# A change to a kernel

A Trainium2 kernel in raw Bass. Each change is traced through the code before it is run; then its result is given, and at the end why.

## The inputs

From the reference program:

~~~python
kernel_name = 'mk_decoder_postln_d1_seqx_r8_a3f4e9'
~~~

The reference program's inputs, by name, type and shape:

~~~text
x: float32 [4, 256, 256]
ctx_2048: float32 [4, 256, 256]
L0_attn_Wq1: float32 [256, 128]
L0_attn_Wq2: float32 [128, 512]
L0_attn_Wk1: float32 [256, 128]
L0_attn_Wk2: float32 [128, 512]
L0_attn_Wv: float32 [256, 512]
L0_attn_Wo: float32 [512, 256]
L0_attn_norm_w: float32 [512]
L0_ffn_w_gate: float32 [1024, 256]
L0_ffn_w_up: float32 [1024, 256]
L0_ffn_w_down: float32 [256, 1024]
~~~

## The kernel

This version passes the check below. Parts that the changes do not touch are left out, as marked.

~~~python
from contextlib import ExitStack
import concourse.bass as bass
from concourse import mybir
F32 = mybir.dt.float32
F32R = mybir.dt.float32r
ALU = mybir.AluOpType
ACT = mybir.ActivationFunctionType
AX_X = mybir.AxisListType.X
P = 128
B = 4
T = 256
TT = T // P
E = 256
EC = E // P
HD = 128
C = 512
CC = C // P
H = 8
D = T // H
Q = P // D
HP = H // 2
F = 1024
FC = F // P
FP = FC // 2
RMS_EPS = 1e-6
LN_EPS = 1e-5
STACK = 3 * D
# ... lines 28 to 51 stand in the diff
        def sb(name, shape, dt=F32):
            return stack.enter_context(nc.sbuf_tensor(name, shape, dt))
        def sem(name):
            return stack.enter_context(nc.semaphore(name))
        def halves(name, shape):
            return sb(name + "_hi", shape, F32R), sb(name + "_lo", shape, F32R)
        w_low = halves("w_low", [P, 2, EC, HD])
        w_high = halves("w_high", [P, 2, C])
        w_v = halves("w_v", [P, EC, C])
        w_o = halves("w_o", [P, CC, E])
        w_gate = halves("w_gate", [P, EC, F])
        w_up = halves("w_up", [P, EC, F])
        w_down = halves("w_down", [P, FC, E])
        prob = sb("prob", [P, H, EC, E])
        raw = prob[:, :, :, :].rearrange("p (s h) c e -> p s (h c e)", s=4)
        normw = sb("normw", [P, CC])
        res_i = sb("res_i", [P, 2, TT, E])
        res = sb("res", [P, B, TT, E])
        xt_raw = sb("xt_raw", [P, 2, EC, T])
        xt = halves("xt", [P, 2, EC, T])
        low = halves("low", [P, 2, T])
        tan = sb("tan", [P, CC, T])
        dec = sb("dec", [P, CC, T])
# ... lines 75 to 79 left out
        x1_h = halves("x1_h", [P, TT, E])
        ctx_t = sb("ctx_t", [P, B, EC, T])
# ... lines 82 to 98 left out
        rms = sb("rms", [P, TT])
# ... lines 100 to 105 left out
        in_xt = [sem("in_xt0"), sem("in_xt1")]
        in_x = [sem("in_x0"), sem("in_x1")]
        in_ctx, in_ctxt = sem("in_ctx"), sem("in_ctxt")
        in_low, in_high, in_v, in_o, in_norm = (sem(n) for n in ("in_low", "in_high", "in_v", "in_o", "in_norm"))
        in_ffn = [sem(f"in_ffn{c}") for c in range(6)]
        low_w_hi, low_w_lo = sem("low_w_hi"), sem("low_w_lo")
        high_w_hi, high_w_lo = sem("high_w_hi"), sem("high_w_lo")
        v_w_hi, v_w_lo = sem("v_w_hi"), sem("v_w_lo")
        o_scaled, o_w_hi, o_w_lo = sem("o_scaled"), sem("o_w_hi"), sem("o_w_lo")
        ffn_w_hi, ffn_w_lo = sem("ffn_w_hi"), sem("ffn_w_lo")
        xt_hi, xt_lo = sem("xt_hi"), sem("xt_lo")
        consts, const_v = sem("consts"), sem("const_v")
        low_done, low_hi, low_lo = sem("low_done"), sem("low_hi"), sem("low_lo")
        value_done, decay_done, query_done = sem("value_done"), sem("decay_done"), sem("query_done")
        tan1, tan2, dec_done, kv_done = sem("tan1"), sem("tan2"), sem("dec_done"), sem("kv_done")
        state_done, qtan, silu_done, out_done = sem("state_done"), sem("qtan"), sem("silu_done"), sem("out_done")
        sq_done, o_hi, o_lo = sem("sq_done"), sem("o_hi"), sem("o_lo")
        squares_done, sq_turned, ms_done, rms_done = sem("squares_done"), sem("sq_turned"), sem("ms_done"), sem("rms_done")
        mixed_done = sem("mixed_done")
        added = [sem(f"added{n}") for n in range(3)]
        bn_done = [sem(f"bn_done{n}") for n in range(3)]
        mv_done = [sem(f"mv_done{n}") for n in range(3)]
        ve_done = [sem(f"ve_done{n}") for n in range(3)]
# ... lines 129 to 135 stand in the diff
        shifted_done, exp_done, sums_done, context_done = sem("shifted_done"), sem("exp_done"), sem("sums_done"), sem("context_done")
        sum_turned, inv_done, inv_spread, weighed = sem("sum_turned"), sem("inv_done"), sem("inv_spread"), sem("weighed")
        x_turned, x2_hi, x2_lo = sem("x_turned"), sem("x2_hi"), sem("x2_lo")
        hidden_done, gtan, gate_done, g_done = sem("hidden_done"), sem("gtan"), sem("gate_done"), sem("g_done")
        g_hi, g_lo, down_done = sem("g_hi"), sem("g_lo"), sem("down_done")
        stored = sem("stored")
        freed_by = {"value": kv_done, "decay": tan1, "query": silu_done, "scores": top_done,
# ... lines 143 to 154 stand in the diff
                    held[n % len(ring)] = step
                    n += 1
# ... lines 157 to 163 stand in the diff
        def _(sp):
            out_v = out.rearrange("b (t p) e -> b p t e", p=P)
            def load_xt(b):
                if b >= 2:
                    sp.wait_ge(xt_lo, b - 1)
                sp.dma_start(xt_raw[:, b % 2, :, :].rearrange("p c t -> p (c t)"), xT[b]).then_inc(in_xt[b % 2], 16)
            def load_x(b):
                if b >= 2:
                    sp.wait_ge(x_out, 16 * (b - 1))
                    sp.wait_ge(x1_lo, b - 1)
                sp.dma_start(res_i[:, b % 2, :, :].rearrange("p t e -> p (t e)"), x[b]).then_inc(in_x[b % 2], 16)
            def load_ctx(b):
                if b >= 1:
                    sp.wait_ge(ctx_lo, b)
                sp.dma_start(ctx_raw[:, :, :].rearrange("p t e -> p (t e)"), ctx[b]).then_inc(in_ctx, 16)
            def stack_rows(dst, parts, b, done):
                for n, src in enumerate(parts):
                    to = dst[n * D:(n + 1) * D, :, :].rearrange("p (j t) e -> p j (t e)", j=Q)
                    sp.dma_start(to.bitcast(F32), src[:, :, :].rearrange("p t e -> p (t e)").bitcast(F32)).then_inc(done, 16)
            def stack_ctx(b):
                sp.wait_ge(ctx_hi, b + 1)
                sp.wait_ge(ctx_lo, b + 1)
                if b >= 1:
                    sp.wait_ge(shifted_done, HP * b)
                stack_rows(c_stack, (ctx_h[0], ctx_h[1], ctx_h[0]), b, ctx_stacked)
            def stack_x(b):
                sp.wait_ge(x1_hi, b + 1)
                sp.wait_ge(x1_lo, b + 1)
                if b >= 1:
                    sp.wait_ge(shifted_done, HP * b)
                stack_rows(x_stack, (x1_h[0], x1_h[0], x1_h[1]), b, x_stacked)
            def move_x(b):
                sp.wait_ge(normed[0], b + 1)
# ... lines 197 to 203 stand in the diff
                    if b >= 1 and n == 0:
                        sp.wait_ge(shifted_done, HP * b)
                    row = x_stack[STACK + n:STACK + n + 1, :, :].rearrange("p h (c m) -> p (h c) m", c=EC)
                    sp.dma_start(row.bitcast(F32), neg[n][:, :].bitcast(F32)).then_inc(neg_stacked, 16)
            def load_ffn(c):
                slot = c % 4
                if c < 4:
                    sp.wait_ge([low_w_lo, high_w_lo, v_w_lo, o_w_lo][c], 1)
                else:
                    sp.wait_ge(ffn_w_lo, c - 3)
                sp.dma_start(raw[:, slot, :], w_ffn[:, c, :]).then_inc(in_ffn[c], 16)
# ... lines 215 to 256 stand in the diff
            def product(dst, weights, moving, terms, last=None):
                n = 0
                for term in terms:
                    for wn, xn in ((0, 0), (0, 1), (1, 0)):
                        ins = nc.tensor.matmul(dst, weights[wn](term), moving[xn](term),
                                               start=(n == 0), stop=(n == 3 * len(terms) - 1))
                        n += 1
                return ins
            def low_proj(b, i):
                ps = place["low", b, i]
                pe.wait_ge(low_w_hi, 1)
                pe.wait_ge(low_w_lo, 1)
                pe.wait_ge(xt_hi, b + 1)
                pe.wait_ge(xt_lo, b + 1)
                for w in range(2):
                    ins = product(ps[:, w * T:(w + 1) * T], [lambda c, h=h: w_low[h][:, w, c, :] for h in (0, 1)],
                                  [lambda c, h=h: xt[h][:, b % 2, c, :] for h in (0, 1)], range(EC))
                ins.then_inc(low_done, 1)
            def value_proj(b, i):
                ps = place["value", b, i]
                pe.wait_ge(v_w_hi, 1)
                pe.wait_ge(v_w_lo, 1)
                for cc in range(CC):
                    ins = product(ps[:, cc, :], [lambda c, h=h: w_v[h][:, c, cc * P:(cc + 1) * P] for h in (0, 1)],
                                  [lambda c, h=h: xt[h][:, b % 2, c, :] for h in (0, 1)], range(EC))
                ins.then_inc(value_done, 1)
            def high_proj(kind, b, i):
                ps = place[kind, b, i]
# ... lines 285 to 289 left out
                for cc in range(CC):
                    ins = product(ps[:, cc, :], [lambda c, h=h: w_high[h][:, w, cc * P:(cc + 1) * P] for h in (0, 1)],
                                  [lambda c, h=h: low[h][:, w, :] for h in (0, 1)], range(1))
                ins.then_inc(done, 1)
            def squares(b, i):
                ps = place["squares", b, i]
# ... lines 296 to 298 left out
                for cc in range(CC):
                    for j in range(Q):
                        ins = nc.tensor.matmul(ps[j * D:(j + 1) * D, 0:TT * D], ones[:, :], sq[:, cc, :, j, :],
                                               start=(cc == 0), stop=(cc == CC - 1))
                ins.then_inc(squares_done, 1)
            def mixed(b, i):
                ps = place["mixed", b, i]
# ... lines 306 to 327 left out
            def shifted(b, i):
                ps = place["shifted", b, i]
                pe.wait_ge(neg_stacked, 32 * (b + 1))
                for h in range(2):
                    for c in range(EC):
                        ins = nc.tensor.matmul(ps[:, 2 * h + c, :], c_stack[0:ROWS, 2 * i + h, c * P:(c + 1) * P],
                                               x_stack[0:ROWS, 2 * i + h, :], start=True, stop=True)
                ins.then_inc(shifted_done, 1)
            def sums(b, i):
                ps = place["sums", b, i]
                pe.wait_ge(exp_done, HP * (b + 1))
                for n in range(TT * EC):
                    t, c = n // EC, n % EC
                    for j in range(Q):
                        ins = nc.tensor.matmul(ps[j * D:(j + 1) * D, 0:E], pick[:, t, :], prob[:, TT * j + t, c, :],
                                               start=(n == 0), stop=(n == TT * EC - 1))
                ins.then_inc(sums_done, 1)
            def context(b, i):
                ps = place["context", b, i]
                if b == 0:
                    pe.wait_ge(in_ctxt, 16)
                for t in range(TT):
                    for c in range(EC):
                        for j in range(Q):
                            first = t * P + j * D
                            ins = nc.tensor.matmul(ps[j * D:(j + 1) * D, t * E:(t + 1) * E],
# ... lines 354 to 356 left out
            def turn_x(b, i):
                ps = place["turn_x", b, i]
                pe.wait_ge(normed[1], b + 1)
                for c in range(EC):
                    for t in range(TT):
                        ins = nc.tensor.transpose(ps[:, c * T + t * P:c * T + (t + 1) * P],
                                                  res[:, b, t, c * P:(c + 1) * P], ident[:, :])
                ins.then_inc(x_turned, 1)
            def hidden(b, i):
                ps = place["hidden", b, i]
# ... lines 367 to 370 left out
                for n, w in enumerate((w_gate, w_up)):
                    for k in range(2):
                        first = (2 * i + k) * P
                        ins = product(ps[:, 2 * n + k, :], [lambda c, h=h: w[h][:, c, first:first + P] for h in (0, 1)],
                                      [lambda c, h=h: x2t[h][:, c, :] for h in (0, 1)], range(EC))
                ins.then_inc(hidden_done, 1)
            def down(b, i):
                ps = place["down", b, i]
                if b == 0:
# ... lines 380 to 402 stand in the diff
                if b >= 1:
                    act.wait_ge(query_done, b)
                nc.scalar.activation(low[0][:, :, :], ps[:, :].rearrange("p (w t) -> p w t", w=2), ACT.Copy).then_inc(low_hi, 1)
            def decay(b, i):
                ps = place["decay", b, 0]
                act.wait_ge(decay_done, b + 1)
                if b >= 1:
                    act.wait_ge(squares_done, b)
                if b == 0:
                    act.wait_ge(const_v, 1)
# ... lines 413 to 418 stand in the diff
                if b >= 1:
                    act.wait_ge(out_done, b)
                nc.scalar.activation(gat[:, :, :], ps[:, :, :], ACT.Tanh, scale=0.5).then_inc(qtan, 1)
            def outputs(b, i):
                act.wait_ge(out_done, b + 1)
                act.wait_ge(kv_done, b + 1)
                act.wait_ge(dec_done, b + 1)
                nc.scalar.activation(tan[:, :, :], dec[:, :, :], ACT.Square).then_inc(sq_done, 1)
                if b >= 1:
                    act.wait_ge(mixed_done, b)
                nc.scalar.activation(o[0][:, :, :], dec[:, :, :], ACT.Copy).then_inc(o_hi, 1)
            def negate(b, i):
# ... lines 431 to 433 left out
                nc.scalar.activation(neg[0][:, :], place["turn_max", b, 0][0:2 * H, 0:P], ACT.Copy, scale=-1.0).then_inc(neg_hi, 1)
            def exp(b, i):
                act.wait_ge(shifted_done, HP * b + i + 1)
# ... lines 437 to 441 left out
                nc.scalar.activation(prob[:, 2 * i:2 * i + 2, :, :].rearrange("p h c e -> p (h c) e"),
                                     place["shifted", b, i][:, :, :], ACT.Exp, scale=ATT_SCALE).then_inc(exp_done, 1)
            def x2_high(b, i):
                act.wait_ge(x_turned, b + 1)
                if b >= 1:
                    act.wait_ge(hidden_done, FP * b)
                nc.scalar.activation(x2t[0][:, :, :], place["turn_x", b, 0][:, :].rearrange("p (c t) -> p c t", c=EC),
                                     ACT.Copy).then_inc(x2_hi, 1)
            def gate(b, i):
                n = FP * b + i
                act.wait_ge(hidden_done, n + 1)
                if n >= 2:
                    act.wait_ge(g_lo, n - 1)
                    act.wait_ge(g_hi, n - 1)
                nc.scalar.activation(gu[:, n % 2, :].rearrange("p (k t) -> p k t", k=2),
                                     place["hidden", b, i][:, 0:2, :], ACT.Tanh, scale=0.5).then_inc(gtan, 1)
            def g_high(b, i):
# ... lines 459 to 473 stand in the diff
            nc.vector.memset(quarter[:, :], 0.25)
            nc.vector.memset(ones[:, :], 1.0).then_inc(const_v, 1)
            def split_xt(b, i):
                s = b % 2
# ... lines 478 to 493 stand in the diff
                                            w_high[0][:, :, :], ALU.subtract).then_inc(high_w_lo, 1)
# ... lines 495 to 500 stand in the diff
                nc.vector.tensor_tensor(low[1][:, :, :], ps[:, :].rearrange("p (w t) -> p w t", w=2), low[0][:, :, :],
                                        ALU.subtract).then_inc(low_lo, 1)
# ... lines 503 to 514 stand in the diff
                dve.wait_ge(dec_done, b + 1)
                dve.wait_ge(kv_done, b + 1)
                for cc in range(CC):
                    nc.vector.tensor_tensor_scan(hid[:, cc, :], dec[:, cc, :], hid[:, cc, :], 0.0, ALU.mult,
                                                 ALU.subtract).then_inc(state_done, 1)
            def silu(b, i):
                dve.wait_ge(qtan, b + 1)
                nc.vector.scalar_tensor_tensor(out=gat[:, :, :], in0=gat[:, :, :], scalar=1.0, in1=place["query", b, 0][:, :, :],
                                               op0=ALU.add, op1=ALU.mult).then_inc(silu_done, 1)
                dve.wait_ge(silu_done, b + 1)
                dve.wait_ge(state_done, CC * (b + 1))
                for cc in range(CC):
                    ins = nc.vector.tensor_tensor(dec[:, cc, :].rearrange("p (t d j) -> p t j d", t=TT, j=Q),
                                                  gat[:, cc, :].rearrange("p (t j d) -> p t j d", t=TT, j=Q),
                                                  hid[:, cc, :].rearrange("p (t j d) -> p t j d", t=TT, j=Q), ALU.mult)
                ins.then_inc(out_done, 1)
            def turn_squares(b, i):
# ... lines 532 to 535 left out
            def norm_stats(n, b, tile):
                if b >= 1:
                    dve.wait_ge(mv_done[n], TT * b)
                for t in range(TT):
                    nc.vector.bn_stats(bn[:, n, t, :], tile[:, t, :]).then_inc(bn_done[n], 1)
                if b >= 1:
                    dve.wait_ge(normed[n], b)
                for t in range(TT):
                    dve.wait_ge(bn_done[n], TT * b + t + 1)
                    nc.vector.bn_aggr(mv[:, n, t, :], bn[:, n, t, :]).then_inc(mv_done[n], 1)
            def norm_apply(n, b, tile):
                dve.wait_ge(rstd_done[n], b + 1)
                for t in range(TT):
                    ins = nc.vector.tensor_scalar(tile[:, t, :], tile[:, t, :], mv[:, n, t, 0:1], rstd[:, n, t:t + 1],
                                                  ALU.subtract, ALU.mult)
                ins.then_inc(normed[n], 1)
            def add_mixed(b, i):
# ... lines 553 to 555 left out
                x_i = res_i[:, b % 2, :, :]
                for t in range(TT):
                    ins = nc.vector.scalar_tensor_tensor(out=x_i[:, t, :], in0=place["mixed", b, 0][:, t * E:(t + 1) * E],
                                                         scalar=rms[:, t:t + 1], in1=x_i[:, t, :],
                                                         op0=ALU.mult, op1=ALU.add)
                ins.then_inc(added[0], 1)
                dve.wait_ge(added[0], b + 1)
                norm_stats(0, b, x_i)
# ... lines 564 to 575 stand in the diff
                    dve.wait_ge(top_turned, b)
                nc.vector.tensor_reduce(top[:, 2 * i:2 * i + 2, :].rearrange("p h c -> p (h c)"),
                                        place["scores", b, i][:, :, :], AX_X, ALU.max).then_inc(top_done, 1)
            def negate_rest(b, i):
                dve.wait_ge(neg_hi, b + 1)
                if b >= 1:
                    dve.wait_ge(neg_stacked, 32 * b)
                nc.vector.scalar_tensor_tensor(out=neg[1][:, :], in0=place["turn_max", b, 0][0:2 * H, 0:P], scalar=-1.0,
                                               in1=neg[0][:, :], op0=ALU.mult, op1=ALU.subtract).then_inc(neg_lo, 1)
            def spread(b, i):
# ... lines 586 to 588 left out
                nc.vector.transpose(sum_t[:, :, :].rearrange("p a c -> p (a c)"), place["sums", b, 0][:, 0:E]).then_inc(sum_turned, 1)
# ... lines 590 to 594 left out
                if b >= 1:
                    dve.wait_ge(added[1], b)
                for t in range(TT):
                    nc.vector.transpose(inv_b[:, t, :].rearrange("p (a c) -> p a c", c=32),
                                        inv[:, t, :].unsqueeze(2).to_broadcast([P, E // 32, 32])).then_inc(inv_spread, 1)
            def weigh(b, i):
                dve.wait_ge(context_done, b + 1)
                dve.wait_ge(inv_spread, TT * (b + 1))
# ... lines 603 to 609 stand in the diff
            def norm2(b, i):
                norm_apply(1, b, res[:, b, :, :])
            def x2_rest(b, i):
                dve.wait_ge(x2_hi, b + 1)
                nc.vector.tensor_tensor(x2t[1][:, :, :], place["turn_x", b, 0][:, :].rearrange("p (c t) -> p c t", c=EC),
                                        x2t[0][:, :, :], ALU.subtract).then_inc(x2_lo, 1)
            def gate(b, i):
                n = FP * b + i
                ps = place["hidden", b, i]
                v = gu[:, n % 2, :].rearrange("p (k t) -> p k t", k=2)
                dve.wait_ge(gtan, n + 1)
                nc.vector.scalar_tensor_tensor(out=v, in0=v, scalar=1.0, in1=ps[:, 0:2, :], op0=ALU.add,
                                               op1=ALU.mult).then_inc(gate_done, 1)
# ... lines 623 to 646 stand in the diff
            nc.gpsimd.memset(ident[:, :], 0.0).then_inc(consts, 1)
            nc.gpsimd.memset(power[:, :], -0.5).then_inc(consts, 1)
            pool.wait_ge(consts, 2)
            nc.gpsimd.affine_select(out=ident[:, :], in_=ident[:, :], compare_op=ALU.not_equal, fill=1.0, base=0,
                                    pattern=[[-1, P]], channel_multiplier=1).then_inc(consts, 1)
# ... lines 652 to 658 left out
            def same(out, in_):
                return nc.gpsimd.tensor_scalar(out, in_, 1.0, 0.0, ALU.mult, ALU.add)
            def split_ctx(b):
                pool.wait_ge(in_ctx, 16 * (b + 1))
                if b >= 1:
                    pool.wait_ge(ctx_stacked, stacks * b)
                same(ctx_h[0][:, :, :], ctx_raw[:, :, :]).then_inc(ctx_hi, 1)
                pool.wait_ge(ctx_hi, b + 1)
                nc.gpsimd.tensor_tensor(ctx_h[1][:, :, :], ctx_raw[:, :, :], ctx_h[0][:, :, :], ALU.subtract).then_inc(ctx_lo, 1)
# ... lines 668 to 677 left out
            def split_ffn(c):
                pool.wait_ge(in_ffn[c], 16)
                w = (w_gate, w_gate, w_up, w_up, w_down, w_down)[c]
                k = c % 2
                hi, lo = (x[:, k, :] if c < 4 else x[:, 4 * k:4 * k + 4, :].rearrange("p k n -> p (k n)") for x in w)
                same(hi, raw[:, c % 4, :]).then_inc(ffn_w_hi, 1)
                pool.wait_ge(ffn_w_hi, c + 1)
                nc.gpsimd.tensor_tensor(lo, raw[:, c % 4, :], hi, ALU.subtract).then_inc(ffn_w_lo, 1)
            def outputs(b, i):
                pool.wait_ge(o_hi, b + 1)
                if b >= 1:
                    pool.wait_ge(mixed_done, b)
                nc.gpsimd.tensor_tensor(o[1][:, :, :], dec[:, :, :], o[0][:, :, :], ALU.subtract).then_inc(o_lo, 1)
            def inv_root(out, var, factor, eps, ve_, done_ve, done, b):
                nc.gpsimd.tensor_scalar(ve_, var, factor, eps, ALU.mult, ALU.add).then_inc(done_ve, 1)
                pool.wait_ge(done_ve, b + 1)
                nc.gpsimd.tensor_tensor(out, ve_, power[:, :], ALU.pow).then_inc(done, 1)
            def rms_root(b, i):
                pool.wait_ge(sq_turned, b + 1)
                if b >= 1:
                    pool.wait_ge(added[0], b)
                inv_root(rms[:, :], sq_t[:, :, 0], 1.0 / C, 16 * RMS_EPS, ms[:, :], ms_done, rms_done, b)
            def norm_root(n, b):
                pool.wait_ge(mv_done[n], TT * (b + 1))
                if b >= 1:
                    pool.wait_ge(normed[n], b)
                inv_root(rstd[:, n, :], mv[:, n, :, 1], 1.0, LN_EPS, ve[:, n, :], ve_done[n], rstd_done[n], b)
            def g_rest(b, i):
                n = FP * b + i
# ... lines 707 to 725 stand in the diff
    import concourse.bacc as bacc
    import numpy as np
    from concourse.bass_utils import run_bass_kernel_spmd
    def rows(w):
        return w.reshape(-1, P, w.shape[-1]).transpose(1, 0, 2).reshape(P, -1)
    def channels(z):
        return z.transpose(0, 2, 1).reshape(B, EC, P, T).transpose(0, 2, 1, 3).reshape(B, P, EC * T)
    def interleaved(z):
        return z.reshape(B, TT, Q, D, E).transpose(0, 3, 2, 1, 4).reshape(B, P, TT * E)
    x, c = np.asarray(x), np.asarray(ctx_2048)
    wq1, wk1, wq2, wk2, wv, wo, norm_w, gate, up, down = (np.asarray(w) for w in (
        L0_attn_Wq1, L0_attn_Wk1, L0_attn_Wq2, L0_attn_Wk2, L0_attn_Wv, L0_attn_Wo, L0_attn_norm_w,
        L0_ffn_w_gate, L0_ffn_w_up, L0_ffn_w_down))
    arrays = {
        "xT": channels(x),
        "x": interleaved(x),
        "ctx": interleaved(c),
        "ctxT": channels(c).transpose(1, 0, 2).reshape(P, B * EC * T),
# ... lines 744 to 754 left out
    x1_dram = nc.dram_tensor("x1_dram", (B, P, TT * E), F32, kind="Internal").ap()
# ... lines 756 to 758 left out
~~~

## The check

Each version is built for the chip and then run in the instruction-level simulator with its race detector on. The run must end, and the outputs must be finite and agree with the reference within bounds. A version can fail by a data race, a semaphore race, a deadlock, NaN or inf, wrong values, a read of memory that it has not written, or a refusal by the build. The simulator fills memory that was never written with NaN and refuses most reads of bytes that still belong to an earlier tile.

## Change 1, to the kernel above

~~~diff
--- before.py
+++ after.py
@@ -28,24 +28,75 @@
 ROWS = STACK + 2
 ATT_SCALE = float(D) ** -0.5
 PLAN = {
-    "mix": [0.0, 11.0, 22.0, 34.0],
-    "att": [18.0, 31.0, 44.0, 60.0],
-    "ffn": [46.0, 62.0, 80.0, 100.0],
+    "pe.low": ([0.0, 11.0, 22.0, 34.0], 1, 0.0),
+    "pe.decay": ([1.6, 12.6, 23.6, 35.6], 1, 0.0),
+    "pe.value": ([3.2, 14.2, 25.2, 37.2], 1, 0.0),
+    "pe.query": ([5.9, 16.9, 27.9, 39.9], 1, 0.0),
+    "pe.squares": ([14.0, 25.0, 36.0, 48.0], 1, 0.0),
+    "pe.mixed": ([15.0, 26.0, 37.0, 49.0], 1, 0.0),
+    "pe.scores": ([23.0, 36.0, 49.0, 65.0], 4, 1.0),
+    "pe.turn_max": ([28.0, 41.0, 54.0, 70.0], 1, 0.0),
+    "pe.shifted": ([32.0, 45.0, 58.0, 74.0], 4, 1.0),
+    "pe.sums": ([37.0, 50.0, 63.0, 79.0], 1, 0.0),
+    "pe.context": ([38.0, 51.0, 64.0, 80.0], 1, 0.0),
+    "pe.turn_x": ([43.0, 56.0, 69.0, 85.0], 1, 0.0),
+    "pe.hidden": ([46.0, 62.0, 80.0, 100.0], 4, 3.0),
+    "pe.down": ([59.0, 75.0, 93.0, 113.0], 2, 2.6),
+    "act.xt": ([-0.2, 10.8, 21.8, 33.8], 1, 0.0),
+    "act.low": ([1.4, 12.4, 23.4, 35.4], 1, 0.0),
+    "act.decay": ([3.0, 14.0, 25.0, 37.0], 1, 0.0),
+    "act.query": ([6.8, 17.8, 28.8, 40.8], 1, 0.0),
+    "act.outputs": ([11.0, 22.0, 33.0, 45.0], 1, 0.0),
+    "act.x1": ([20.0, 31.0, 42.0, 54.0], 1, 0.0),
+    "act.negate": ([29.0, 42.0, 55.0, 71.0], 1, 0.0),
+    "act.exp": ([33.0, 46.0, 59.0, 75.0], 4, 1.0),
+    "act.x2": ([44.0, 57.0, 70.0, 86.0], 1, 0.0),
+    "act.gate": ([49.0, 65.0, 83.0, 103.0], 4, 3.0),
+    "act.g": ([51.0, 67.0, 85.0, 105.0], 4, 3.0),
+    "dve.xt": ([0.0, 11.0, 22.0, 34.0], 1, 0.0),
+    "dve.low": ([1.7, 12.7, 23.7, 35.7], 1, 0.0),
+    "dve.recur": ([6.0, 17.0, 28.0, 40.0], 1, 0.0),
+    "dve.silu": ([7.0, 18.0, 29.0, 41.0], 1, 0.0),
+    "dve.squares": ([14.5, 25.5, 36.5, 48.5], 1, 0.0),
+    "dve.mixed": ([17.5, 28.5, 39.5, 51.5], 1, 0.0),
+    "dve.norm1": ([19.0, 30.0, 41.0, 53.0], 1, 0.0),
+    "dve.x1": ([20.1, 31.1, 42.1, 54.1], 1, 0.0),
+    "dve.max": ([24.0, 37.0, 50.0, 66.0], 4, 1.0),
+    "dve.negate": ([29.1, 42.1, 55.1, 71.1], 1, 0.0),
+    "dve.spread": ([38.0, 51.0, 64.0, 80.0], 1, 0.0),
+    "dve.weigh": ([40.0, 53.0, 66.0, 82.0], 1, 0.0),
+    "dve.norm2": ([42.0, 55.0, 68.0, 84.0], 1, 0.0),
+    "dve.x2": ([44.1, 57.1, 70.1, 86.1], 1, 0.0),
+    "dve.gate": ([49.5, 65.5, 83.5, 103.5], 4, 3.0),
+    "dve.down": ([62.0, 78.0, 96.0, 116.0], 2, 2.6),
+    "dve.norm3": ([66.5, 82.5, 100.5, 120.5], 1, 0.0),
+    "pool.outputs": ([9.0, 20.0, 31.0, 43.0], 1, 0.0),
+    "pool.rms": ([14.8, 25.8, 36.8, 48.8], 1, 0.0),
+    "pool.norm1": ([18.0, 29.0, 40.0, 52.0], 1, 0.0),
+    "pool.ctx": ([3.0, 30, 42.0, 60.0], 1, 0.0),
+    "pool.norm2": ([41.0, 54.0, 67.0, 83.0], 1, 0.0),
+    "pool.g": ([51.5, 67.5, 85.5, 105.5], 4, 3.0),
+    "pool.norm3": ([66.0, 82.0, 100.0, 120.0], 1, 0.0),
+    "pool.weights": ([10.0], 6, 3.0),
+    "sp.xt": ([-1, 1.0, 20.0, 30.0], 1, 0.0),
+    "sp.ctx": ([2.0, 26, 39, 56], 1, 0.0),
+    "sp.x": ([1.5, 10.0, 30.0, 42.0], 1, 0.0),
+    "sp.weights": ([6.0], 6, 2.0),
+    "sp.ctx_t": ([12.0], 1, 0.0),
+    "sp.stack_ctx": ([8.0, 37.0, 54.0, 75.0], 1, 0.0),
+    "sp.stack_x": ([20.5, 38.0, 55.0, 76.0], 1, 0.0),
+    "sp.move_x": ([21.0, 32.0, 43.0, 55.0], 1, 0.0),
+    "sp.stack_max": ([31.0, 44.0, 60.0, 83.0], 1, 0.0),
+    "sp.store": ([80.0, 96.0, 111.0, 130.0], 1, 0.0),
 }
-def in_order(steps):
+def in_order(engine):
     out = []
-    for phase, at, name, parts, each in steps:
-        for b in range(B):
-            for i in range(parts):
-                out.append((PLAN[phase][b] + at + i * each, len(out), name, b, i))
+    for name, (starts, parts, each) in PLAN.items():
+        if name.split(".")[0] == engine:
+            for b, start in enumerate(starts):
+                for i in range(parts):
+                    out.append((start + i * each, len(out), name.split(".")[1], b, i))
     return [(name, b, i) for _, _, name, b, i in sorted(out)]
-PE_STEPS = [
-    ("mix", 0.0, "low", 1, 0), ("mix", 3.2, "value", 1, 0), ("mix", 1.6, "decay", 1, 0),
-    ("mix", 5.9, "query", 1, 0), ("mix", 14.0, "squares", 1, 0), ("mix", 15.0, "mixed", 1, 0),
-    ("att", 5.0, "scores", HP, 1.0), ("att", 10.0, "turn_max", 1, 0), ("att", 14.0, "shifted", HP, 1.0),
-    ("att", 19.0, "sums", 1, 0), ("att", 20.0, "context", 1, 0), ("att", 25.0, "turn_x", 1, 0),
-    ("ffn", 0.0, "hidden", FP, 3.0), ("ffn", 13.0, "down", 1, 0),
-]
 PAIR_KINDS = ("value", "decay", "query", "scores", "shifted", "hidden")
 def decoder_layer(nc, xT, x, ctx, ctxT, w1, w2, wv, wo, norm, w_ffn, out, x1_dram):
     with ExitStack() as stack:
@@ -129,7 +180,7 @@
         rstd_done = [sem(f"rstd_done{n}") for n in range(3)]
         normed = [sem(f"normed{n}") for n in range(3)]
         ctx_hi, ctx_lo, ctx_stacked = sem("ctx_hi"), sem("ctx_lo"), sem("ctx_stacked")
-        x1_hi, x1_lo, x_stacked, x_moved = sem("x1_hi"), sem("x1_lo"), sem("x_stacked"), [sem("x_moved0"), sem("x_moved1")]
+        x1_hi, x1_lo, x_stacked, x_moved = sem("x1_hi"), sem("x1_lo"), sem("x_stacked"), [sem(f"x_moved{b}") for b in range(B)]
         x_out = sem("x_out")
         scores_done, top_done, top_turned = sem("scores_done"), sem("top_done"), sem("top_turned")
         neg_hi, neg_lo, neg_stacked = sem("neg_hi"), sem("neg_lo"), sem("neg_stacked")
@@ -143,12 +194,11 @@
                     "shifted": exp_done, "hidden": g_done, "low": low_lo, "squares": sq_turned,
                     "mixed": added[0], "turn_max": neg_lo, "sums": sum_turned, "context": weighed,
                     "turn_x": x2_lo, "down": added[2]}
-        parts_of = {s[2]: s[3] for s in PE_STEPS}
         place, before = {}, {}
         for ring, kinds in ((pair, True), (single, False)):
             held = [None] * len(ring)
             n = 0
-            for step in in_order(PE_STEPS):
+            for step in in_order("pe"):
                 if (step[0] in PAIR_KINDS) == kinds:
                     place[step] = ring[n % len(ring)]
                     before[step] = held[n % len(ring)]
@@ -157,7 +207,7 @@
         def wait_freed(pe, step):
             if before[step] is not None:
                 kind, b, i = before[step]
-                pe.wait_ge(freed_by[kind], parts_of[kind] * b + i + 1)
+                pe.wait_ge(freed_by[kind], PLAN["pe." + kind][1] * b + i + 1)
         stacks = 16 * 3
         block = stack.enter_context(nc.Block())
         @block.sync
@@ -197,7 +247,7 @@
                 sp.dma_start(x1_dram[b], res_i[:, b % 2, :, :].rearrange("p t e -> p (t e)")).then_inc(x_out, 16)
                 sp.wait_ge(x_out, 16 * (b + 1))
                 sp.dma_start(res[:, b, :, :].rearrange("p t e -> p (t e)"),
-                             x1_dram[b].rearrange("(d j) e -> j d e", j=Q)).then_inc(x_moved[b % 2], 16)
+                             x1_dram[b].rearrange("(d j) e -> j d e", j=Q)).then_inc(x_moved[b], 16)
             def stack_max(b):
                 for n, ready in ((0, neg_hi), (1, neg_lo)):
                     sp.wait_ge(ready, b + 1)
@@ -215,42 +265,21 @@
             def store(b):
                 sp.wait_ge(normed[2], b + 1)
                 sp.dma_start(out_v[b], res[:, b, :, :]).then_inc(stored, 16)
+            def load_ctx_t(b):
+                sp.dma_start(ctx_t[:, :, :, :].rearrange("p b c t -> p (b c t)"), ctxT).then_inc(in_ctxt, 16)
             sp.dma_start(raw[:, 0, 0:2 * EC * HD], w1).then_inc(in_low, 16)
             load_xt(0)
             sp.dma_start(raw[:, 1, :], w2).then_inc(in_high, 16)
             sp.dma_start(raw[:, 2, :], wv).then_inc(in_v, 16)
-            load_xt(1)
             sp.dma_start(normw[:, :], norm).then_inc(in_norm, 16)
             sp.dma_start(raw[:, 3, :], wo).then_inc(in_o, 16)
-            load_x(0)
-            load_ctx(0)
-            stack_ctx(0)
-            load_ffn(0)
-            load_xt(2)
-            load_ffn(1)
-            load_ffn(2)
-            load_x(1)
-            load_ffn(3)
-            sp.dma_start(ctx_t[:, :, :, :].rearrange("p b c t -> p (b c t)"), ctxT).then_inc(in_ctxt, 16)
-            load_ffn(4)
-            load_ffn(5)
-            stack_x(0)
-            load_ctx(1)
-            load_xt(3)
-            move_x(0)
-            load_x(2)
-            stack_max(0)
-            for b in range(1, B):
-                stack_ctx(b)
-                stack_x(b)
-                if b + 1 < B:
-                    load_ctx(b + 1)
-                move_x(b)
-                if b + 2 < B:
-                    load_x(b + 2)
-                stack_max(b)
-            for b in range(B):
-                store(b)
+            do = {"xt": load_xt, "x": load_x, "ctx": load_ctx, "ctx_t": load_ctx_t, "stack_ctx": stack_ctx,
+                  "stack_x": stack_x, "move_x": move_x, "stack_max": stack_max, "store": store}
+            for kind, b, i in in_order("sp"):
+                if kind == "weights":
+                    load_ffn(i)
+                elif (kind, b) != ("xt", 0):
+                    do[kind](b)
             sp.wait_ge(stored, 16 * B)
         @block.tensor
         def _(pe):
@@ -380,23 +409,34 @@
                     pe.wait_ge(ffn_w_lo, 6)
                 pe.wait_ge(g_hi, FP * (b + 1))
                 pe.wait_ge(g_lo, FP * (b + 1))
-                for t in range(TT):
-                    ins = product(ps[:, t * E:(t + 1) * E], [lambda c, h=h: g[h][:, c, t * P:(t + 1) * P] for h in (0, 1)],
-                                  [lambda c, h=h: w_down[h][:, c, :] for h in (0, 1)], range(FC))
-                ins.then_inc(down_done, 1)
+                product(ps[:, 0:E], [lambda c, h=h: g[h][:, c, i * P:(i + 1) * P] for h in (0, 1)],
+                        [lambda c, h=h: w_down[h][:, c, :] for h in (0, 1)], range(FC)).then_inc(down_done, 1)
             do = {"low": low_proj, "value": value_proj, "squares": squares, "mixed": mixed, "scores": scores,
                   "turn_max": turn_max, "shifted": shifted, "sums": sums, "context": context,
                   "turn_x": turn_x, "hidden": hidden, "down": down,
                   "decay": lambda b, i: high_proj("decay", b, i), "query": lambda b, i: high_proj("query", b, i)}
-            for kind, b, i in in_order(PE_STEPS):
+            for kind, b, i in in_order("pe"):
                 wait_freed(pe, (kind, b, i))
                 do[kind](b, i)
         @block.scalar
         def _(act):
-            act.wait_ge(in_high, 16)
-            nc.scalar.activation(w_high[0][:, :, :], raw[:, 1, :].rearrange("p (w n) -> p w n", w=2), ACT.Copy).then_inc(high_w_hi, 1)
-            act.wait_ge(in_v, 16)
-            nc.scalar.activation(w_v[0][:, :, :], raw[:, 2, :].rearrange("p (c n) -> p c n", c=EC), ACT.Copy).then_inc(v_w_hi, 1)
+            def xt_high(b, i):
+                s = b % 2
+                act.wait_ge(in_xt[s], 16 * (b // 2 + 1))
+                if b >= 2:
+                    act.wait_ge(value_done, b - 1)
+                    act.wait_ge(low_done, b - 1)
+                nc.scalar.activation(xt[0][:, s, :, :], xt_raw[:, s, :, :], ACT.Copy).then_inc(xt_hi, 1)
+                if b == 0:
+                    act.wait_ge(in_high, 16)
+                    nc.scalar.activation(w_high[0][:, :, :], raw[:, 1, :].rearrange("p (w n) -> p w n", w=2), ACT.Copy).then_inc(high_w_hi, 1)
+                    act.wait_ge(in_v, 16)
+                    nc.scalar.activation(w_v[0][:, :, :], raw[:, 2, :].rearrange("p (c n) -> p c n", c=EC), ACT.Copy).then_inc(v_w_hi, 1)
+            def x1_high(b, i):
+                act.wait_ge(normed[0], b + 1)
+                if b >= 1:
+                    act.wait_ge(x_stacked, stacks * b)
+                nc.scalar.activation(x1_h[0][:, :, :], res_i[:, b % 2, :, :], ACT.Copy).then_inc(x1_hi, 1)
             def low_high(b, i):
                 ps = place["low", b, 0]
                 act.wait_ge(low_done, b + 1)
@@ -413,6 +453,12 @@
                 nc.scalar.activation(tan[:, :, :], ps[:, :, :], ACT.Tanh, scale=0.5).then_inc(tan1, 1)
                 act.wait_ge(tan1, b + 1)
                 nc.scalar.activation(tan[:, :, :], tan[:, :, :], ACT.Tanh, bias=quarter[:, 0:1], scale=0.25).then_inc(tan2, 1)
+                act.wait_ge(tan2, b + 1)
+                if b >= 1:
+                    act.wait_ge(o_lo, b)
+                    act.wait_ge(o_hi, b)
+                    act.wait_ge(sq_done, b)
+                nc.scalar.activation(dec[:, :, :], tan[:, :, :], ACT.Copy, bias=0.5, scale=0.5).then_inc(dec_done, 1)
             def query(b, i):
                 ps = place["query", b, 0]
                 act.wait_ge(query_done, b + 1)
@@ -459,15 +505,12 @@
                 n = FP * b + i
                 act.wait_ge(g_done, n + 1)
                 if b >= 1:
-                    act.wait_ge(down_done, b)
+                    act.wait_ge(down_done, TT * b)
                 nc.scalar.activation(g[0][:, 2 * i:2 * i + 2, :], gu[:, n % 2, :].rearrange("p (k t) -> p k t", k=2),
                                      ACT.Copy).then_inc(g_hi, 1)
-            steps = [("mix", 1.4, "low", 1, 0), ("mix", 3.0, "decay", 1, 0), ("mix", 6.8, "query", 1, 0),
-                     ("mix", 11.0, "outputs", 1, 0), ("att", 11.0, "negate", 1, 0), ("att", 15.0, "exp", HP, 1.0),
-                     ("att", 26.0, "x2", 1, 0), ("ffn", 3.0, "gate", FP, 3.0), ("ffn", 5.0, "g", FP, 3.0)]
-            do = {"low": low_high, "decay": decay, "query": query, "outputs": outputs, "negate": negate,
+            do = {"xt": xt_high, "x1": x1_high, "low": low_high, "decay": decay, "query": query, "outputs": outputs, "negate": negate,
                   "exp": exp, "x2": x2_high, "gate": gate, "g": g_high}
-            for kind, b, i in in_order(steps):
+            for kind, b, i in in_order("act"):
                 do[kind](b, i)
         @block.vector
         def _(dve):
@@ -478,16 +521,8 @@
                 dve.wait_ge(in_xt[s], 16 * (b // 2 + 1))
                 if b >= 2:
                     dve.wait_ge(value_done, b - 1)
-                nc.vector.tensor_copy(xt[0][:, s, :, :], xt_raw[:, s, :, :]).then_inc(xt_hi, 1)
                 dve.wait_ge(xt_hi, b + 1)
                 nc.vector.tensor_tensor(xt[1][:, s, :, :], xt_raw[:, s, :, :], xt[0][:, s, :, :], ALU.subtract).then_inc(xt_lo, 1)
-            raw_low = raw[:, 0, 0:2 * EC * HD].rearrange("p (w n) -> p w n", w=2)
-            low_view = [w[:, :, :, :].rearrange("p w c n -> p w (c n)") for w in w_low]
-            dve.wait_ge(in_low, 16)
-            nc.vector.tensor_copy(low_view[0], raw_low).then_inc(low_w_hi, 1)
-            dve.wait_ge(low_w_hi, 1)
-            nc.vector.tensor_tensor(low_view[1], raw_low, low_view[0], ALU.subtract).then_inc(low_w_lo, 1)
-            def split_early(b, i):
                 if b == 0:
                     dve.wait_ge(high_w_hi, 1)
                     nc.vector.tensor_tensor(w_high[1][:, :, :], raw[:, 1, :].rearrange("p (w n) -> p w n", w=2),
@@ -495,6 +530,12 @@
                     dve.wait_ge(v_w_hi, 1)
                     nc.vector.tensor_tensor(w_v[1][:, :, :], raw[:, 2, :].rearrange("p (c n) -> p c n", c=EC),
                                             w_v[0][:, :, :], ALU.subtract).then_inc(v_w_lo, 1)
+            raw_low = raw[:, 0, 0:2 * EC * HD].rearrange("p (w n) -> p w n", w=2)
+            low_view = [w[:, :, :, :].rearrange("p w c n -> p w (c n)") for w in w_low]
+            dve.wait_ge(in_low, 16)
+            nc.vector.tensor_copy(low_view[0], raw_low).then_inc(low_w_hi, 1)
+            dve.wait_ge(low_w_hi, 1)
+            nc.vector.tensor_tensor(low_view[1], raw_low, low_view[0], ALU.subtract).then_inc(low_w_lo, 1)
             def low_rest(b, i):
                 ps = place["low", b, 0]
                 dve.wait_ge(low_hi, b + 1)
@@ -503,12 +544,7 @@
             def recur(b, i):
                 dve.wait_ge(tan2, b + 1)
                 if b >= 1:
-                    dve.wait_ge(state_done, CC * b)
                     dve.wait_ge(out_done, b)
-                    dve.wait_ge(o_lo, b)
-                    dve.wait_ge(o_hi, b)
-                    dve.wait_ge(sq_done, b)
-                nc.vector.tensor_scalar(dec[:, :, :], tan[:, :, :], 0.5, 0.5, ALU.mult, ALU.add).then_inc(dec_done, 1)
                 dve.wait_ge(value_done, b + 1)
                 nc.vector.scalar_tensor_tensor(out=hid[:, :, :], in0=tan[:, :, :], scalar=1.0, in1=place["value", b, 0][:, :, :],
                                                op0=ALU.subtract, op1=ALU.mult).then_inc(kv_done, 1)
@@ -564,12 +600,9 @@
             def norm1(b, i):
                 x_i = res_i[:, b % 2, :, :]
                 norm_apply(0, b, x_i)
-                dve.wait_ge(normed[0], b + 1)
-                if b >= 1:
-                    dve.wait_ge(x_stacked, stacks * b)
-                nc.vector.tensor_copy(x1_h[0][:, :, :], x_i).then_inc(x1_hi, 1)
+            def x1_rest(b, i):
                 dve.wait_ge(x1_hi, b + 1)
-                nc.vector.tensor_tensor(x1_h[1][:, :, :], x_i, x1_h[0][:, :, :], ALU.subtract).then_inc(x1_lo, 1)
+                nc.vector.tensor_tensor(x1_h[1][:, :, :], res_i[:, b % 2, :, :], x1_h[0][:, :, :], ALU.subtract).then_inc(x1_lo, 1)
             def maximum(b, i):
                 dve.wait_ge(scores_done, HP * b + i + 1)
                 if b >= 1:
@@ -603,7 +636,7 @@
                 nc.vector.tensor_tensor(inv_b[:, :, :], place["context", b, 0][:, :].rearrange("p (t e) -> p t e", t=TT),
                                         inv_b[:, :, :], ALU.mult).then_inc(weighed, 1)
                 dve.wait_ge(weighed, b + 1)
-                dve.wait_ge(x_moved[b % 2], 16 * (b // 2 + 1))
+                dve.wait_ge(x_moved[b], 16)
                 nc.vector.tensor_tensor(res[:, b, :, :], res[:, b, :, :], inv_b[:, :, :], ALU.add).then_inc(added[1], 1)
                 dve.wait_ge(added[1], b + 1)
                 norm_stats(1, b, res[:, b, :, :])
@@ -623,24 +656,19 @@
                 dve.wait_ge(gate_done, n + 1)
                 nc.vector.tensor_tensor(v, v, ps[:, 2:4, :], ALU.mult).then_inc(g_done, 1)
             def add_down(b, i):
-                dve.wait_ge(down_done, b + 1)
+                dve.wait_ge(down_done, TT * b + i + 1)
                 dve.wait_ge(normed[1], b + 1)
-                nc.vector.scalar_tensor_tensor(out=res[:, b, :, :], in0=place["down", b, 0][:, :].rearrange("p (t e) -> p t e", t=TT),
-                                               scalar=0.5, in1=res[:, b, :, :], op0=ALU.mult, op1=ALU.add).then_inc(added[2], 1)
-                dve.wait_ge(added[2], b + 1)
-                norm_stats(2, b, res[:, b, :, :])
+                nc.vector.scalar_tensor_tensor(out=res[:, b, i, :], in0=place["down", b, i][:, 0:E], scalar=0.5,
+                                               in1=res[:, b, i, :], op0=ALU.mult, op1=ALU.add).then_inc(added[2], 1)
+                if i == TT - 1:
+                    dve.wait_ge(added[2], TT * (b + 1))
+                    norm_stats(2, b, res[:, b, :, :])
             def norm3(b, i):
                 norm_apply(2, b, res[:, b, :, :])
-            steps = [("mix", 0.0, "xt", 1, 0), ("mix", 0.5, "early", 1, 0), ("mix", 1.7, "low", 1, 0), ("mix", 6.0, "recur", 1, 0),
-                     ("mix", 7.0, "silu", 1, 0), ("mix", 14.5, "turn_squares", 1, 0), ("mix", 17.5, "add_mixed", 1, 0),
-                     ("mix", 19.0, "norm1", 1, 0), ("att", 6.0, "max", HP, 1.0), ("att", 11.1, "negate", 1, 0),
-                     ("att", 20.0, "spread", 1, 0), ("att", 22.0, "weigh", 1, 0), ("att", 24.0, "norm2", 1, 0),
-                     ("att", 26.1, "x2", 1, 0), ("ffn", 3.5, "gate", FP, 3.0), ("ffn", 19.0, "add_down", 1, 0),
-                     ("ffn", 20.5, "norm3", 1, 0)]
-            do = {"xt": split_xt, "early": split_early, "low": low_rest, "recur": recur, "silu": silu, "turn_squares": turn_squares,
-                  "add_mixed": add_mixed, "norm1": norm1, "max": maximum, "negate": negate_rest, "spread": spread,
-                  "weigh": weigh, "norm2": norm2, "x2": x2_rest, "gate": gate, "add_down": add_down, "norm3": norm3}
-            for kind, b, i in in_order(steps):
+            do = {"xt": split_xt, "low": low_rest, "recur": recur, "silu": silu, "squares": turn_squares,
+                  "mixed": add_mixed, "x1": x1_rest, "norm1": norm1, "max": maximum, "negate": negate_rest, "spread": spread,
+                  "weigh": weigh, "norm2": norm2, "x2": x2_rest, "gate": gate, "down": add_down, "norm3": norm3}
+            for kind, b, i in in_order("dve"):
                 do[kind](b, i)
         @block.gpsimd
         def _(pool):
@@ -707,19 +735,11 @@
                 pool.wait_ge(g_hi, n + 1)
                 nc.gpsimd.tensor_tensor(g[1][:, 2 * i:2 * i + 2, :], gu[:, n % 2, :].rearrange("p (k t) -> p k t", k=2),
                                         g[0][:, 2 * i:2 * i + 2, :], ALU.subtract).then_inc(g_lo, 1)
-            def weights(b, i):
-                if b == 0:
-                    for c in range(2 * i, 2 * i + 2):
-                        split_ffn(c)
             split_wo()
-            split_ctx(0)
-            steps = [("mix", 9.0, "outputs", 1, 0), ("mix", 10.0, "weights", 3, 6), ("mix", 14.8, "rms", 1, 0), ("mix", 18.0, "norm1", 1, 0),
-                     ("att", 4.0, "ctx", 1, 0), ("att", 23.0, "norm2", 1, 0), ("ffn", 5.5, "g", FP, 3.0),
-                     ("ffn", 20.0, "norm3", 1, 0)]
             do = {"outputs": outputs, "rms": rms_root, "norm1": lambda b, i: norm_root(0, b),
                   "norm2": lambda b, i: norm_root(1, b), "norm3": lambda b, i: norm_root(2, b), "g": g_rest,
-                  "weights": weights, "ctx": lambda b, i: split_ctx(b + 1) if b + 1 < B else None}
-            for kind, b, i in in_order(steps):
+                  "weights": lambda b, i: split_ffn(i), "ctx": lambda b, i: split_ctx(b)}
+            for kind, b, i in in_order("pool"):
                 do[kind](b, i)
 def kernel(x, ctx_2048, L0_attn_Wq1, L0_attn_Wq2, L0_attn_Wk1, L0_attn_Wk2, L0_attn_Wv, L0_attn_Wo,
            L0_attn_norm_w, L0_ffn_w_gate, L0_ffn_w_up, L0_ffn_w_down):
~~~

### Trace

**Step 1. The diff, hunk by hunk.**
- `PLAN` holds absolute start times per engine step. `in_order(engine)` sorts by (time, index). `PE_STEPS` goes.
- `x_moved` becomes four semaphores, and `move_x` and `weigh` use `x_moved[b]`.
- `wait_freed` reads part counts from `PLAN`. `pe.down` now has two parts.
- SP: the hand order becomes the sorted plan. `load_ctx_t` is a function.
- PE `down`: one `t` per part, into `ps[:, 0:E]`.
- ACT: gains `xt_high`, `x1_high` and the `dec` write in `decay`. `g_high` waits `down_done >= TT * b`.
- DVE: loses those three writes. "early" folds into `split_xt`, `x1_rest` is separate, `add_down` works per part.
- Pool: `ctx` and `weights` are planned directly.

**Step 2. Names.** Does every planned kind have a function? ACT has xt, low, decay, query, outputs, x1, negate, exp, x2, gate, g. DVE has all 17, including `squares`, `mixed` and `down`. Pool has eight. SP's `weights` calls `load_ffn(i)`, and `("xt", 0)` is skipped because it was issued earlier. Nothing is missing.

**Step 3. SP order.** Sorted: xt1, x0, ctx0, w0, w1, stack_ctx0, x1, w2, w3, ctx_t, w4, w5, xt2, stack_x0, move_x0, ctx1, xt3, x2, stack_max0, move_x1, stack_ctx1, stack_x1, ctx2, x3, move_x2, stack_max1, stack_ctx2, stack_x2, move_x3, ctx3, stack_max2, stack_ctx3, stack_x3, store0, stack_max3, store1, store2, store3.

**Step 4. Does SP block at the start?** w4 waits `ffn_w_lo >= 1`. Pool reaches weights(0) at 10 after ctx(0) and outputs(0). ctx0 was issued before, and outputs(0) needs ACT outputs(0) at 11. ACT's xt(1) at 10.8 needs xt1, issued first. w5 waits 2, which is pool at 13. xt2 follows, and its first users are ACT at 21.8 and DVE at 22. No cycle here.

**Step 5. The middle of SP.** stack_max0 needs negate(0), before which ACT runs xt(2), decay(2) and query(2), and none needs later SP work. move_x1 waits `normed[0] >= 2` (DVE at 30), after max(0), fed by stack_x0. stack_ctx1 waits `shifted_done >= 4`, which needs stack_max0, earlier. move_x2 waits for norm1(2) at 41, after max(1), which needs stack_ctx1 and stack_x1, both earlier.

move_x3 is the tight one. It needs DVE norm1(3) at 53, behind max(2) parts 0 to 2, which need stack_x2. Both are at 55.0. `sp.stack_x` stands before `sp.move_x` in `PLAN`, so the lower index goes first. ACT x1(3) waits `x_stacked >= 144`, also supplied by stack_x2.

**Step 6. The tail of SP.** store0 stands before stack_max3 and waits `normed[2] >= 1`. DVE reaches norm3(0) at 66.5 after max(3,0) at 66, which needs stack_ctx3 and stack_x3, already issued. Nothing before it needs stack_max3. Deadlock is ruled out there.

**Step 7. `dec` on ACT.** The write waits `tan2 >= b+1`, so the same-engine read of `tan` is ordered. The old readers of `dec` are the scan, `o[0]`, `o[1]` and Square. For b=1 the waits are `o_lo`, `o_hi` and `sq_done` >= 1. ACT outputs waited `out_done`, and silu waited `state_done` before that, so the scan is covered transitively. Can it block itself? decay(1) at 14 needs ACT outputs(0) at 11 and pool outputs(0) at 9. decay(2) at 25 needs ACT 22 and pool 20. decay(3) at 37 needs ACT 33 and pool 31, the latter after pool ctx(1) at 30, loaded by ctx1 at 26. All come earlier on their queues. `scale=0.5, bias=0.5` on Copy gives `0.5*tan+0.5`, the same value. The Trainium skill's ScalarE page allows immediate scale and bias; whether the builder takes this form for Copy is not shown, and Copy with scale is already used.

**Step 8. Removed DVE waits in `recur`.** `hid` is overwritten after `out_done >= b`, and silu's reads of `hid` complete by then. The scan's writes were awaited in silu through `state_done`. `tan` is read by `kv` while ACT reads it too, which is harmless. ACT Square, which overwrites `tan`, waits `kv_done` and `dec_done`. Scans still wait `dec_done` and `kv_done`.

**Step 9. `xt` on ACT.** For b=2, slot 0 was read by low(0) and value(0). ACT waits `value_done` and `low_done` >= 1. DVE's `xt[1]` write comes after `xt_hi >= 3`, so it inherits both. load_xt(2) waits `xt_lo >= 1`, which implies ACT finished reading `xt_raw` and both engines passed their `in_xt[0] >= 16` wait, so no semaphore race arises. At b=0 ACT splits `w_high` and `w_v` after xt_hi, and DVE follows with `high_w_hi` and `v_w_hi`. load_ffn(1) and load_ffn(2) wait on the lo signals, which come after both reads.

**Step 10. `x1` on ACT.** It waits `normed[0] >= b+1` and `x_stacked >= 48*b`. DVE's `x1_h[1]` write waits `x1_hi >= b+1` and inherits that. load_x(2) waits `x1_lo >= 1` and `x_out >= 16`, covering the three readers of `res_i`. ACT x1(1) at 31 needs norm1(1) at 30, which is behind negate(0) at 29.1 and ACT's 29. No loop.

**Step 11. `down` in two parts.** Counts: PE makes 1 and 2 for b=0, 7 and 8 for b=3. DVE waits `TT*b+i+1` (1, 2, ..., 8). g_high for b=1 waits 2, so both parts have read `g`. Pool's `g[1]` write follows `g_hi`. `wait_freed` uses `2*b+i+1` on `added[2]`, incremented once per part. Stats wait `added[2] >= TT*(b+1)`. Each part is its own start-to-stop group of 24 matmuls in its own allocation.

**Step 12. Single ring shift.** The ring length is in left-out lines. With two slots, the order around b=0 is turn_max2, turn_x1, down(0,0), down(0,1), sums2, context2. sums2 waits `added[2] >= 1` (DVE 62). context2 waits 2 (DVE 64.6). Before 64.6 DVE runs spread(2) at 64, which needs only sums2, and weigh(2) at 66 is the one needing context2. For b=1: sums3 needs DVE 78, context3 needs DVE 80.6, spread(3) is at 80.0 and weigh(3) at 82. That holds. A longer ring only loosens this. The pair ring order is unchanged: the value/decay index swap meets no tie.

**Step 13. `x_moved` and pool.** Each `x_moved[b]` gets one 16 and weigh waits 16. move_x(b) waits for its own `x_out` before reading DRAM back. Pool ctx(1), ctx(2), ctx(3) at 30, 42, 60 find loads issued at 26, 39, 56 and stacks at 8, 37, 54. load_ctx waits `ctx_lo`, so `in_ctx` is never shared in flight.

**Step 14. Weighing.** Nothing found breaks order or values. The riskiest new access is ACT's write of `dec`, closed by `act.wait_ge(o_lo, b)` with `o_hi` and `sq_done`. The riskiest order is stack_x2 against move_x3, closed by the index tie-break. What remains is the unseen ring sizes and left-out waits. The forecast is a pass.

Verdict before the run: it passes the check (chance of passing: 88 in 100).

### Result

The version passed the check.

## Why change 1 passed

A near version failed with a semaphore race:

~~~text
SemaphoreRace: DVE (I-2289) waits for semaphore $179 x_moved1 >= 16, which can be met by SP (I-105) (incremented it to 16) and also by SP (I-147) (incremented it to 32): on hardware the wait may pass after either.
~~~

From that version to this one:

~~~diff
--- before.py
+++ after.py
@@ -69,5 +69,5 @@
     "dve.x2": ([44.1, 57.1, 70.1, 86.1], 1, 0.0),
     "dve.gate": ([49.5, 65.5, 83.5, 103.5], 4, 3.0),
-    "dve.down": ([65.0, 81.0, 99.0, 119.0], 2, 0.5),
+    "dve.down": ([62.0, 78.0, 96.0, 116.0], 2, 2.6),
     "dve.norm3": ([66.5, 82.5, 100.5, 120.5], 1, 0.0),
     "pool.outputs": ([9.0, 20.0, 31.0, 43.0], 1, 0.0),
@@ -88,5 +88,5 @@
     "sp.move_x": ([21.0, 32.0, 43.0, 55.0], 1, 0.0),
     "sp.stack_max": ([31.0, 44.0, 60.0, 83.0], 1, 0.0),
-    "sp.store": ([70.0, 90.0, 101.0, 120.0], 1, 0.0),
+    "sp.store": ([80.0, 96.0, 111.0, 130.0], 1, 0.0),
 }
 def in_order(engine):
@@ -181,5 +181,5 @@
         normed = [sem(f"normed{n}") for n in range(3)]
         ctx_hi, ctx_lo, ctx_stacked = sem("ctx_hi"), sem("ctx_lo"), sem("ctx_stacked")
-        x1_hi, x1_lo, x_stacked, x_moved = sem("x1_hi"), sem("x1_lo"), sem("x_stacked"), [sem("x_moved0"), sem("x_moved1")]
+        x1_hi, x1_lo, x_stacked, x_moved = sem("x1_hi"), sem("x1_lo"), sem("x_stacked"), [sem(f"x_moved{b}") for b in range(B)]
         x_out = sem("x_out")
         scores_done, top_done, top_turned = sem("scores_done"), sem("top_done"), sem("top_turned")
@@ -248,5 +248,5 @@
                 sp.wait_ge(x_out, 16 * (b + 1))
                 sp.dma_start(res[:, b, :, :].rearrange("p t e -> p (t e)"),
-                             x1_dram[b].rearrange("(d j) e -> j d e", j=Q)).then_inc(x_moved[b % 2], 16)
+                             x1_dram[b].rearrange("(d j) e -> j d e", j=Q)).then_inc(x_moved[b], 16)
             def stack_max(b):
                 for n, ready in ((0, neg_hi), (1, neg_lo)):
@@ -637,5 +637,5 @@
                                         inv_b[:, :, :], ALU.mult).then_inc(weighed, 1)
                 dve.wait_ge(weighed, b + 1)
-                dve.wait_ge(x_moved[b % 2], 16 * (b // 2 + 1))
+                dve.wait_ge(x_moved[b], 16)
                 nc.vector.tensor_tensor(res[:, b, :, :], res[:, b, :, :], inv_b[:, :, :], ALU.add).then_inc(added[1], 1)
                 dve.wait_ge(added[1], b + 1)
~~~

The easiest place to break is the move of `res`. In the new SP order `move_x(3)`, at 55.0, comes before `stack_ctx(3)`, and it waits only for `normed[0] >= 4` and `x_out`. On DVE `norm1(3)` and `weigh(1)` both start at 53.0. `"dve.norm1"` stands earlier in `PLAN`, so `norm1(3)` signals before `weigh(1)` has met its wait. Nothing orders the last DMA of `move_x(3)` after that wait, nor after the increment of `move_x(1)` that the wait counts.

With two semaphores both moves raise `x_moved1`, to 16 and then to 32. The near version's message says exactly this of `x_moved1 >= 16`, with SP I-105 and I-147, likely `move_x(1)` and `move_x(3)`. Here `[sem(f"x_moved{b}") for b in range(B)]`, `.then_inc(x_moved[b], 16)` and `dve.wait_ge(x_moved[b], 16)` leave one increment per wait.

The passing kernel shared the pair safely. Its `move_x(3)` followed `stack_x(3)`, which waits `shifted_done >= 12`. That count needs `stack_max(2)`, which waits for `neg_lo >= 3`, signalled by DVE at 55.1, after `weigh(1)`.

The race rule comes from the message. The Trainium skill's page on DMA bandwidth and descriptors adds that two DMAs in flight on one semaphore can fill a wait early. The near version also differs in the `dve.down` and `sp.store` times, which the message does not touch.

On a chip. No chip run of this version is shown, and a pass in the simulator leaves that open.

The trace in hindsight. The forecast was right. Step 13 decided it: each `x_moved[b]` gets one 16. It did not say why sharing would now race, though step 5 had placed `move_x(3)` after `norm1(3)` at 53. The missing link is that `norm1(3)` precedes `weigh(1)` on DVE. Step 14 ranked the `dec` write and the order of `stack_x(2)` and `move_x(3)` above this place.

Step 12 assumed a ring of two slots, since the ring lengths are in left-out lines. Step 7 left open whether `ACT.Copy` takes bias and scale together. The pass does not give the ring length. It shows that the build takes this form of `ACT.Copy` and that the run in the simulator ends without a deadlock.

To carry over. When DMA steps are reordered on the issuing queue and several share a semaphore, check for each wait that something orders the next increment of that semaphore after the wait is met or after the increments that the wait counts, ties in the plan included.
